# A change to a kernel

A Trainium2 kernel in raw Bass. Each change is traced through the code before it is run; then its result is given, and at the end why.

## The inputs

From the reference program:

~~~python
kernel_name = 'mk_conv_seq_d1_conv_nhwc128_78db3b'
~~~

The reference program's inputs, by name, type and shape:

~~~text
x: float32 [32, 56, 56, 128]
L0_conv_g1: float32 [128]
L0_conv_b1: float32 [128]
L0_conv_w_qkv: float32 [128, 384]
L0_conv_b_qkv: float32 [384]
L0_conv_w_proj: float32 [128, 128]
L0_conv_b_proj: float32 [128]
L0_conv_rel_table: float32 [169, 4]
L0_conv_g2: float32 [128]
L0_conv_b2: float32 [128]
L0_conv_w_fc1: float32 [128, 512]
L0_conv_b_fc1: float32 [512]
L0_conv_w_fc2: float32 [512, 128]
L0_conv_b_fc2: float32 [128]
~~~

## The kernel

This version passes the check below. Parts that the changes do not touch are left out, as marked.

~~~python
from contextlib import ExitStack
import numpy as np
import concourse.bass as bass
from concourse import mybir
F32 = mybir.dt.float32
ALU = mybir.AluOpType
ACT = mybir.ActivationFunctionType
AX_X = mybir.AxisListType.X
ROWS = COLS = 56
C = 128
HEADS = 4
HD = C // HEADS
WIN = 7
SHIFT = 3
N = WIN * WIN
HIDDEN = 4 * C
CHUNKS = HIDDEN // C
WINDOWS = COLS // WIN
PAIRS = WINDOWS // 2
HALF = 64
BANDS = 2
BAND = WINDOWS * N
STEP_ROWS = BANDS * WIN
STEPS = ROWS // STEP_ROWS
TOK = BANDS * COLS
TILES = WIN
STEP = TILES * TOK
IMG = ROWS * COLS
WHOLE = WINDOWS - 1
HEAD = WIN - SHIFT
FIRST = 4
HALVES = ((0, FIRST), (FIRST, TILES))
LOADS = [2, 2, 2, 3]
SCALE = float(HD) ** -0.5
EPS = 1e-5
PER_QKVO = 8
O_USE = (0, 1)
Q_USE, K_USE, V_USE = (2, 5), (3, 6), (4, 7)
BEFORE_STEP_0 = 6
class At:
    def __init__(self, img, s, attn=True, nxt=True, mlp=True):
        self.img, self.s = img, s
        self.attn, self.nxt, self.mlp = attn, nxt, mlp
    def count(self, per, k, d=0):
        return self.img * (STEPS * per) + ((self.s + d) * per + k)
    def slot(self, d=0):
        return (self.s + d) % STEPS
    def image(self, d=0):
        return self.img + (self.s + d) // STEPS
def wait(eng, sem, value):
    if isinstance(value, int) and value <= 0:
        return
    eng.wait_ge(sem, value)
def run_steps(eng, images, step):
    step(At(-1, STEPS - 1, attn=False, mlp=False))
    for s in range(STEPS):
        step(At(0, s, mlp=s > 0))
    if images > 2:
        with eng.Fori(1, images - 1) as img:
            for s in range(STEPS):
                step(At(img, s))
    for s in range(STEPS):
        step(At(images - 1, s, nxt=s < STEPS - 1))
    step(At(images, 0, attn=False, nxt=False))
def swin_block(nc, x, g1, b1, w_qkv, b_qkv, w_proj, b_proj, rel_flipped, g2, b2, w_fc1, b_fc1, w_fc2,
               b_fc2, mask, out):
    images = x.shape[0]
    with ExitStack() as ctx:
        def sb(name, shape, dt=F32):
            return ctx.enter_context(nc.sbuf_tensor(name, shape, dt))
        def sem(name):
            return ctx.enter_context(nc.semaphore(name))
        x_in = sb("x_in", [TOK, STEPS, TILES, C])
        stream = sb("stream", [TOK, STEPS, TILES, C])
        xn1 = sb("xn1", [TOK, TILES, C])
# ... lines 76 to 82 left out
        ve1 = sb("ve1", [TOK, TILES])
        ve2 = sb("ve2", [TOK, TILES])
        rstd1 = sb("rstd1", [TOK, TILES])
# ... lines 86 to 91 left out
        hT = sb("hT", [C, CHUNKS, STEP])
# ... lines 93 to 115 left out
        bias_h = sb("bias_h", [C, CHUNKS])
# ... lines 117 to 122 left out
        minus_half = sb("minus_half", [TOK, TILES])
        ident = sb("ident", [128, 128])
        psum = ctx.enter_context(nc.psum_tensor("psum", [128, 8, 512], F32))
        S_BANK, QKVO_BANK, TOK_BANK = 0, 4, 6
# ... lines 127 to 136 left out
        kd_filled = [sem(f"kd_filled{i}") for i in range(BANDS)]
# ... lines 138 to 142 left out
        var1_ready = sem("var1_ready")
        xn1_ready = sem("xn1_ready")
        scores_biased = sem("scores_biased")
        max_done = sem("max_done")
        scores_shifted = sem("scores_shifted")
        sum_done = sem("sum_done")
        inv_ready = sem("inv_ready")
        residual_added = sem("residual_added")
# ... lines 151 to 155 left out
        out_added = sem("out_added")
        x_biased = sem("x_biased")
        rstd1_ready = sem("rstd1_ready")
        probs_normed = sem("probs_normed")
        rstd2_ready = sem("rstd2_ready")
        x1_biased = sem("x1_biased")
        xT_made = sem("xT_made")
        qkvo_made = sem("qkvo_made")
        scores_made = sem("scores_made")
        probsT_made = sem("probsT_made")
        proj_made = sem("proj_made")
        x2T_made = sem("x2T_made")
        fc1_made = sem("fc1_made")
        fc2_made = sem("fc2_made")
        xT_copied = sem("xT_copied")
        qkvo_copied = sem("qkvo_copied")
        exp_done = sem("exp_done")
        probsT_copied = sem("probsT_copied")
        x2T_copied = sem("x2T_copied")
        gelu_done = sem("gelu_done")
        def qkvo_psum(use):
            return psum[:, QKVO_BANK + use % 2, :]
        def scores_psum(band):
            b = psum[:, S_BANK + 2 * band:S_BANK + 2 * band + 2, 0:2 * HEADS * N]
            return b.rearrange("p b (a n) -> p b a n", a=2)
        def tok_psum(use):
            return psum[:, TOK_BANK + use % 2, :]
        def qkvo_count(at, use, d=0):
            return at.count(PER_QKVO, BEFORE_STEP_0 + use + 1, d)
        X2T, FC1, FC2A, XT, FC2B, PROJ = 0, 2, 10, 11, 13, 14
        def token_pieces(s, dram, img, tile):
            pieces = []
            for band in range(BANDS):
                row = STEP_ROWS * s + WIN * band + SHIFT
                whole = min(WIN, ROWS - row)
                for first, t0, t1 in ((row, 0, whole), (0, whole, WIN)):
                    if t0 < t1:
                        rows = dram[img, first * COLS:(first + t1 - t0) * COLS, :]
                        pieces.append((rows.rearrange("(t p) c -> p t c", p=COLS),
                                       tile[COLS * band:COLS * (band + 1), t0:t1, :]))
            assert len(pieces) == LOADS[s]
            return pieces
        def dma_count(s, img):
            return img * (16 * LOADS[s]) + 16 * LOADS[s]
        def load_rel(eng, half):
            eng.wait_ge(rel_cleared, 1)
            for ni in range(WIN):
                for nj in range(WIN):
                    p = HALF * half + WIN * ni + nj
                    i0, j0 = WIN - 1 - ni, WIN - 1 - nj
                    eng.dma_start(rel[p:p + 1, :, :].rearrange("p h (i j) -> p h i j", i=WIN),
                                  rel_flipped[:, :, i0:i0 + WIN, j0:j0 + WIN]).then_inc(rel_loaded, 16)
        block = ctx.enter_context(nc.Block())
        @block.sync
        def _(sp):
            def load(img, s):
                for src, dst in token_pieces(s, x, img, x_in[:, s, :, :]):
                    sp.dma_start(dst, src).then_inc(x_loaded[s], 16)
            def store(img, s):
                for dst, src in token_pieces(s, out, img, stream[:, s, :, :]):
                    sp.dma_start(dst, src).then_inc(out_stored[s], 16)
            load(0, 0)
            for dst, src in ((wqkv[:, :], w_qkv), (vecs[:, 0:1], g1), (vecs[:, 1:2], b1), (vecs[:, 2:3], g2),
                             (vecs[:, 3:4], b2), (bqkv[:, :], b_qkv), (wproj[:, :], w_proj),
                             (wfc1_raw[:, :], w_fc1), (bfc1[:, :], b_fc1),
                             (wfc2[:, :, :], w_fc2.rearrange("(k p) n -> p k n", p=C)),
                             (brow_proj_in[:, :], b_proj.to_broadcast([TOK, C])),
                             (brow_fc2[:, :], b_fc2.to_broadcast([TOK, C])),
                             (mask_sb[:, :, :, :], mask)):
                sp.dma_start(dst, src).then_inc(weights_loaded, 16)
            load_rel(sp, 0)
            for s in range(1, STEPS):
                load(0, s)
            def fill_kd(at, band):
                wait(sp, qkvo_copied, qkvo_count(at, K_USE[band]))
                wait(sp, scores_made, at.count(2, band + 1))
                for h in range(HEADS):
                    rows = slice(HD * h, HD * (h + 1))
                    sp.dma_start(kd[rows, band, h, :], kT[rows, band, :]).then_inc(kd_filled[band], 16)
            def step(at):
                if at.attn and not (isinstance(at.img, int) and at.img == images - 1):
                    wait(sp, xn1_ready, at.count(2, 2))
                    wait(sp, x_biased, at.count(1, 1))
                    load(at.image(STEPS), at.slot())
                if at.mlp:
                    wait(sp, out_added, at.count(2, 2, -1))
                    store(at.image(-1), at.slot(-1))
                if at.nxt:
                    fill_kd(at, 0)
                    fill_kd(at, 1)
            run_steps(sp, images, step)
            for s in range(STEPS):
                sp.wait_ge(out_stored[s], dma_count(s, images - 1))
        @block.gpsimd
        def _(pool):
            pool.memset(ident[:, :], 0.0).then_inc(ident_zeroed, 1)
            pool.wait_ge(ident_zeroed, 1)
            pool.affine_select(out=ident[:, :], in_=ident[:, :], compare_op=ALU.not_equal, fill=1.0, base=0,
                               pattern=[[-1, 128]], channel_multiplier=1).then_inc(ident_ready, 1)
            pool.memset(minus_half[:, :], -0.5).then_inc(consts_ready, 1)
            pool.wait_ge(consts_ready, 2)
            pool.wait_ge(weights_loaded, 13 * 16)
            def step(at):
                if at.nxt:
                    wait(pool, x_loaded[at.slot(1)], dma_count(at.slot(1), at.image(1)))
                    before = at.image(1) - 1
                    wait(pool, out_stored[at.slot(1)],
                         0 if isinstance(before, int) and before < 0 else dma_count(at.slot(1), before))
                    pool.tensor_tensor(stream[:, at.slot(1), :, :], x_in[:, at.slot(1), :, :],
                                       brow_proj[:, :].unsqueeze(1).to_broadcast([TOK, TILES, C]),
                                       ALU.add).then_inc(x_biased, 1)
                    wait(pool, var1_ready, at.count(1, 1, 1))
                    pool.tensor_tensor(rstd1[:, :], ve1[:, :], minus_half[:, :], ALU.pow).then_inc(rstd1_ready, 1)
                if at.attn:
                    for band in range(BANDS):
                        wait(pool, inv_ready, at.count(2, band + 1))
                        p = probs[:, band, :, :, 0:N].rearrange("p a h m -> p (a h) m")
                        r = row_inv[:, band, :, :].rearrange("p a h -> p (a h)")
                        pool.tensor_tensor(p, p, r.unsqueeze(2).to_broadcast([128, PAIRS * HEADS, N]),
                                           ALU.mult).then_inc(probs_normed, 1)
                    wait(pool, var2_ready, at.count(1, 1))
                    pool.tensor_tensor(rstd2[:, :], ve2[:, :], minus_half[:, :], ALU.pow).then_inc(rstd2_ready, 1)
                    wait(pool, xn2_ready, at.count(2, 2))
                    pool.tensor_tensor(stream[:, at.slot(), :, :], stream[:, at.slot(), :, :],
                                       brow_fc2[:, :].unsqueeze(1).to_broadcast([TOK, TILES, C]),
                                       ALU.add).then_inc(x1_biased, 1)
            run_steps(pool, images, step)
        @block.scalar
        def _(act):
            load_rel(act, 1)
            act.wait_ge(weights_ready, 1)
            act.wait_ge(consts_ready, 2)
            def columns_shifted(image, windows, copy):
                last = windows[:, WHOLE, :, :]
                copy(image[:, :, SHIFT:SHIFT + WHOLE * WIN].rearrange("c i (w j) -> c w i j", j=WIN),
                     windows[:, 0:WHOLE, :, :])
                copy(image[:, :, COLS - HEAD:COLS], last[:, :, 0:HEAD])
                return copy(image[:, :, 0:SHIFT], last[:, :, HEAD:WIN])
            def exp(at, band, d=0):
                wait(act, scores_shifted, at.count(2, band + 1, d))
                wait(act, probsT_made, at.count(4, 2 * band + 2, d - 1))
                act.activation(probs[:, band, :, :, 0:N].rearrange("p a h m -> p (a h) m"),
                               scores[:, band, :, :, :].rearrange("p a h m -> p (a h) m"), ACT.Exp).then_inc(exp_done, 1)
            def copy_probsT(at, band):
                for f in range(2):
                    wait(act, probsT_made, at.count(4, 2 * band + f + 1))
                    act.activation(probsT[:, band, 2 * f:2 * f + 2, :, :].rearrange("p a q n -> p (a q n)"),
                                   psum[:, S_BANK + 2 * band + f, :], ACT.Copy).then_inc(probsT_copied, 1)
            def copy_o(at, band):
                use = O_USE[band]
                wait(act, qkvo_made, qkvo_count(at, use))
                windows = qkvo_psum(use)[:, 0:BAND].rearrange("c (w i j) -> c w i j", i=WIN, j=WIN)
                columns_shifted(oT[:, :, band, :], windows,
                                lambda image, win: act.activation(image, win, ACT.Copy)).then_inc(qkvo_copied, 1)
            def copy_x(h):
                t0, t1 = HALVES[h]
                for band in range(BANDS):
                    rows = tok_psum(XT + h)[:, 0:(t1 - t0) * TOK].rearrange("c (t b j) -> c t b j", b=BANDS, j=COLS)
                    windows = xT[:, band, :, :].rearrange("c w (i j) -> c w i j", j=WIN)
                    last = columns_shifted(rows[:, :, band, :], windows[:, :, t0:t1, :],
                                           lambda image, win: act.activation(win, image, ACT.Copy))
                return last
            def copy_qkv(at, band):
                wait(act, kd_filled[band], at.count(16 * HEADS, 16 * HEADS))
                for use, dst, bias in ((Q_USE[band], qT, bias_q), (K_USE[band], kT, bias_k)):
                    wait(act, qkvo_made, qkvo_count(at, use))
                    act.activation(dst[:, band, :], qkvo_psum(use)[:, 0:BAND], ACT.Identity,
                                   bias=bias[:, :]).then_inc(qkvo_copied, 1)
                use = V_USE[band]
                wait(act, qkvo_made, qkvo_count(at, use))
                for hp in range(2):
                    p = slice(HALF * hp, HALF * hp + N)
                    v = qkvo_psum(use)[p, :].rearrange("m (w q d) -> m w q d", w=WINDOWS, q=2)
                    last = act.activation(vd[p, band, :, :, hp, :], v, ACT.Copy)
                last.then_inc(qkvo_copied, 1)
            def step(at):
                if at.mlp:
                    for h, (t0, t1) in enumerate(HALVES):
                        wait(act, x2T_made, at.count(2, h + 1, -1))
                        act.activation(x2T[:, t0 * TOK:t1 * TOK], tok_psum(X2T + h)[:, 0:(t1 - t0) * TOK],
                                       ACT.Copy).then_inc(x2T_copied, 1)
                    for n in range(BANDS * CHUNKS):
                        band, chunk = divmod(n, CHUNKS)
                        wait(act, fc1_made, at.count(BANDS * CHUNKS, n + 1, -1))
                        act.activation(hT[:, chunk, band * BAND:(band + 1) * BAND], tok_psum(FC1 + n)[:, 0:BAND],
                                       ACT.Gelu, bias=bias_h[:, chunk:chunk + 1]).then_inc(gelu_done, 1)
                if at.attn:
                    exp(at, 1)
                    copy_probsT(at, 0)
                    copy_o(at, 0)
                    copy_probsT(at, 1)
                if at.nxt:
                    for h in range(2):
                        wait(act, xT_made, at.count(2, h + 1, 1))
                        copy_x(h).then_inc(xT_copied, 1)
                if at.attn:
                    copy_o(at, 1)
                if at.nxt:
                    copy_qkv(at, 0)
                    copy_qkv(at, 1)
                    exp(at, 0, 1)
            run_steps(act, images, step)
        @block.vector
        def _(dve):
# ... lines 360 to 375 left out
            dve.tensor_tensor(bias_v[:, :], made[:, 2:3], bqkv[:, 2:3], ALU.add)
            dve.tensor_tensor(bias_h[:, :], made[:, 3:3 + CHUNKS], bfc1[:, :], ALU.add).then_inc(bias_v_ready, 1)
            dve.wait_ge(bias_v_ready, 1)
            dve.tensor_copy(bias_v_wide[:, :], bias_v[:, 0:1].to_broadcast([C, TOK])).then_inc(bias_v_ready, 1)
# ... lines 380 to 388 left out
            def raw_stats(src, raw, t0, t1):
                for t in range(t0, t1):
                    last = dve.bn_stats(raw[:, t, :], src[:, t, :])
                return last
            def mean_var(raw, part, mean, ve, raw_done, parts_done, stats_done, ready, n):
                mean0, mean1 = raw[:, :, 1], raw[:, :, 4]
                wait(dve, raw_done, n)
                dve.tensor_tensor(part[:, 0, :], mean0, mean1, ALU.add)
                dve.tensor_tensor(part[:, 1, :], mean0, mean1, ALU.subtract)
                dve.scalar_tensor_tensor(part[:, 2, :], raw[:, :, 2], C * EPS, raw[:, :, 5], ALU.add,
                                         ALU.add).then_inc(parts_done, 1)
                wait(dve, parts_done, n)
                dve.tensor_scalar(mean[:, :], part[:, 0, :], 0.5, None, ALU.mult)
                dve.scalar_tensor_tensor(part[:, 3, :], part[:, 1, :], 0.25, part[:, 1, :], ALU.mult,
                                         ALU.mult).then_inc(stats_done, 1)
                wait(dve, stats_done, n)
                dve.scalar_tensor_tensor(ve[:, :], part[:, 2, :], 1.0 / C, part[:, 3, :], ALU.mult,
                                         ALU.add).then_inc(ready, 1)
            def normalise(dst, src, mean, rstd, ready):
                for t0, t1 in HALVES:
                    for t in range(t0, t1):
                        last = dve.tensor_scalar(dst[:, t, :], src[:, t, :], mean[:, t:t + 1], rstd[:, t:t + 1],
                                                 ALU.subtract, ALU.mult)
                    last.then_inc(ready, 1)
            def shift_scores(at, band, d=0):
                sc = scores[:, band, :, :, :].rearrange("p (b a) h m -> p b (a h m)", b=2)
                rows = scores[:, band, :, :, :].rearrange("p a h m -> p (a h) m")
                mx = row_max[:, band, :, :].rearrange("p a h -> p (a h)")
                last_band = int(at.s == STEPS - 1 and band == BANDS - 1)
                wait(dve, scores_made, at.count(2, band + 1, d))
                wait(dve, exp_done, at.count(2, band + 1, d - 1))
                dve.tensor_tensor(sc, scores_psum(band).rearrange("p b a n -> p b (a n)"),
                                  bias_rel[:, last_band, :, :, :].rearrange("p (b a) h m -> p b (a h m)", b=2),
                                  ALU.add).then_inc(scores_biased, 1)
                wait(dve, scores_biased, at.count(2, band + 1, d))
                dve.tensor_reduce(mx, rows, AX_X, ALU.max).then_inc(max_done, 1)
                wait(dve, max_done, at.count(2, band + 1, d))
                dve.tensor_tensor(rows, rows, mx.unsqueeze(2).to_broadcast([128, HEADS * PAIRS, N]),
                                  ALU.subtract).then_inc(scores_shifted, 1)
            def inverse_sums(at, band):
                p = probs[:, band, :, :, 0:N].rearrange("p a h m -> p (a h) m")
                s = row_sum[:, band, :, :].rearrange("p a h -> p (a h)")
                r = row_inv[:, band, :, :].rearrange("p a h -> p (a h)")
                wait(dve, exp_done, at.count(2, band + 1))
                dve.tensor_reduce(s, p, AX_X, ALU.add).then_inc(sum_done, 1)
                wait(dve, sum_done, at.count(2, band + 1))
                dve.reciprocal(r, s).then_inc(inv_ready, 1)
            def add_to_stream(slot, use, h):
                t0, t1 = HALVES[h]
                s = stream[:, slot, t0:t1, :].rearrange("p t c -> p (t c)")
                return dve.tensor_tensor(s, tok_psum(use)[0:TOK, 0:(t1 - t0) * C], s, ALU.add)
            def step(at):
                if at.attn:
                    inverse_sums(at, 0)
                if at.nxt:
                    wait(dve, x_loaded[at.slot(1)], dma_count(at.slot(1), at.image(1)))
                    wait(dve, xn1_ready, at.count(2, 2))
                    raw_stats(x_in[:, at.slot(1), :, :], raw1, 0, TILES).then_inc(raw1_done, 1)
                    mean_var(raw1, part1, mean1, ve1, raw1_done, parts1_done, stats1_done, var1_ready,
                             at.count(1, 1, 1))
                if at.attn:
                    shift_scores(at, 1)
                if at.nxt:
                    wait(dve, rstd1_ready, at.count(1, 1, 1))
                    wait(dve, xT_made, at.count(2, 2))
                    normalise(xn1, x_in[:, at.slot(1), :, :], mean1, rstd1, xn1_ready)
                if at.mlp:
                    wait(dve, x1_biased, at.count(1, 1, -1))
                    wait(dve, fc2_made, at.count(2, 1, -1))
                    add_to_stream(at.slot(-1), FC2A, 0).then_inc(out_added, 1)
                if at.attn:
                    inverse_sums(at, 1)
                if at.mlp:
                    wait(dve, fc2_made, at.count(2, 2, -1))
                    add_to_stream(at.slot(-1), FC2B, 1).then_inc(out_added, 1)
                if at.attn:
                    wait(dve, x_biased, at.count(1, 1))
                    for h in range(2):
                        wait(dve, proj_made, at.count(2, h + 1))
                        add_to_stream(at.slot(), PROJ + h, h).then_inc(residual_added, 1)
                    for h, (t0, t1) in enumerate(HALVES):
                        wait(dve, residual_added, at.count(2, h + 1))
                        last = raw_stats(stream[:, at.slot(), :, :], raw2, t0, t1)
                    last.then_inc(raw2_done, 1)
                    mean_var(raw2, part2, mean2, ve2, raw2_done, parts2_done, stats2_done, var2_ready, at.count(1, 1))
                    wait(dve, rstd2_ready, at.count(1, 1))
                    wait(dve, x2T_made, at.count(2, 2, -1))
                    normalise(xn2, stream[:, at.slot(), :, :], mean2, rstd2, xn2_ready)
                if at.nxt:
                    shift_scores(at, 0, 1)
            run_steps(dve, images, step)
        @block.tensor
        def _(pe):
# ... lines 482 to 490 left out
            pe.matmul(psum[0:TOK, QKVO_BANK + 1, 0:C], bias_v_wide[:, :], wproj[:, :], start=True,
                      stop=True).then_inc(brow_product, 1)
            pe.wait_ge(weights_ready, 2)
            pe.wait_ge(ident_ready, 1)
            pe.wait_ge(consts_ready, 2)
            def score_pair(band, pair):
                for w in range(2):
                    cols = slice((2 * pair + w) * N, (2 * pair + w + 1) * N)
                    last = pe.matmul(scores_psum(band)[HALF * w:HALF * w + N, pair // 2, pair % 2, :],
                                     qT[:, band, cols], kd[:, band, :, cols], start=True, stop=True)
                if pair == PAIRS - 1:
                    last.then_inc(scores_made, 1)
            def transpose_tiles(src, use, h):
                t0, t1 = HALVES[h]
                for t in range(t0, t1):
                    last = pe.transpose(tok_psum(use)[:, (t - t0) * TOK:(t - t0 + 1) * TOK], src[:, t, :],
                                        ident[0:TOK, 0:TOK])
                return last
            def transpose_probs(at, band):
                wait(pe, probs_normed, at.count(2, band + 1))
                for f in range(2):
                    for n in range(4):
                        pair, hq = 2 * f + n // 2, n % 2
                        last = pe.transpose(psum[:, S_BANK + 2 * band + f, 128 * n:128 * (n + 1)],
                                            probs[:, band, pair, 2 * hq:2 * hq + 2, :].rearrange("p h m -> p (h m)"),
                                            ident[:, :])
                    last.then_inc(probsT_made, 1)
            def attend(at, band):
                wait(pe, probsT_copied, at.count(4, 2 * band + 2))
                wait(pe, qkvo_copied, qkvo_count(at, V_USE[band], -1))
                for w in range(WINDOWS):
                    for hq in range(2):
                        last = pe.matmul(qkvo_psum(O_USE[band])[HALF * hq:HALF * (hq + 1), w * N:(w + 1) * N],
                                         vd[:, band, w, hq, :, :].rearrange("m p d -> m (p d)"),
                                         probsT[:, band, w // 2, hq, HALF * (w % 2):HALF * (w % 2) + N],
                                         start=True, stop=True)
                last.then_inc(qkvo_made, 1)
            def make_qk(at, band):
                wait(pe, xT_copied, at.count(2, 2, 1))
                for use, w in ((Q_USE[band], wq), (K_USE[band], wk)):
                    wait(pe, qkvo_copied, qkvo_count(at, use - 2))
                    pe.matmul(qkvo_psum(use)[:, 0:BAND], w[:, :], xT[:, band, :, :].rearrange("c w n -> c (w n)"),
                              start=True, stop=True).then_inc(qkvo_made, 1)
            def value_pair(band, pair):
                use = V_USE[band]
                for w in (2 * pair, 2 * pair + 1):
                    for hp in range(2):
                        last = pe.matmul(qkvo_psum(use)[HALF * hp:HALF * hp + N, w * HALF:(w + 1) * HALF],
                                         xT[:, band, w, :], wv[:, hp, :, :].rearrange("c q d -> c (q d)"),
                                         start=True, stop=True)
                if pair == PAIRS - 1:
                    last.then_inc(qkvo_made, 1)
            def project(at, h):
                t0, t1 = HALVES[h]
                for t in range(t0, t1):
                    last = pe.matmul(tok_psum(PROJ + h)[0:TOK, (t - t0) * C:(t - t0 + 1) * C],
                                     oT[:, t, :, :].rearrange("c b j -> c (b j)"), wproj[:, :], start=True, stop=True)
                last.then_inc(proj_made, 1)
            def make_hidden(at, n):
                band, chunk = divmod(n, CHUNKS)
                if n < 2:
                    wait(pe, x2T_copied, at.count(2, n + 1, -1))
                else:
                    wait(pe, gelu_done, at.count(BANDS * CHUNKS, n - 1, -1))
                pe.matmul(tok_psum(FC1 + n)[:, 0:BAND], wfc1[:, chunk * C:(chunk + 1) * C],
                          x2T[:, band * BAND:(band + 1) * BAND], start=True, stop=True).then_inc(fc1_made, 1)
            def make_out(at, use, h):
                t0, t1 = HALVES[h]
                for t in range(t0, t1):
                    for chunk in range(CHUNKS):
                        last = pe.matmul(tok_psum(use)[0:TOK, (t - t0) * C:(t - t0 + 1) * C],
                                         hT[:, chunk, t * TOK:(t + 1) * TOK], wfc2[:, chunk, :],
                                         start=chunk == 0, stop=chunk == CHUNKS - 1)
                last.then_inc(fc2_made, 1)
            def step(at):
                if at.mlp:
                    for h in range(2):
                        wait(pe, xn2_ready, at.count(2, h + 1, -1))
                        wait(pe, residual_added, at.count(2, h + 1, -1))
                        transpose_tiles(xn2, X2T + h, h).then_inc(x2T_made, 1)
                if at.attn:
                    wait(pe, kd_filled[1], at.count(16 * HEADS, 16 * HEADS))
                    wait(pe, probsT_copied, at.count(4, 4, -1))
                for n in range(CHUNKS):
                    if at.attn:
                        score_pair(1, n)
                    if at.mlp:
                        make_hidden(at, n)
                if at.mlp:
                    for n in range(CHUNKS, BANDS * CHUNKS):
                        make_hidden(at, n)
                if at.attn:
                    transpose_probs(at, 0)
                if at.mlp:
                    wait(pe, gelu_done, at.count(BANDS * CHUNKS, BANDS * CHUNKS, -1))
                    make_out(at, FC2A, 0)
                if at.attn:
                    attend(at, 0)
                    transpose_probs(at, 1)
                if at.nxt:
                    wait(pe, xn1_ready, at.count(2, 1, 1))
                    transpose_tiles(xn1, XT, 0).then_inc(xT_made, 1)
                    wait(pe, xn1_ready, at.count(2, 2, 1))
                    wait(pe, out_added, at.count(2, 1, -1))
                    transpose_tiles(xn1, XT + 1, 1).then_inc(xT_made, 1)
                if at.mlp:
                    if at.nxt:
                        wait(pe, xT_copied, at.count(2, 1, 1))
                    make_out(at, FC2B, 1)
                if at.attn:
                    attend(at, 1)
                if at.nxt:
                    make_qk(at, 0)
                if at.attn:
                    wait(pe, qkvo_copied, qkvo_count(at, O_USE[1]))
                    if at.nxt:
                        wait(pe, xT_copied, at.count(2, 2, 1))
                    wait(pe, out_added, at.count(2, 1, -1))
                    project(at, 0)
                    wait(pe, out_added, at.count(2, 2, -1))
                    project(at, 1)
                if at.nxt:
                    wait(pe, qkvo_copied, qkvo_count(at, V_USE[0] - 2))
                    for pair in range(PAIRS):
                        value_pair(0, pair)
                    make_qk(at, 1)
                    wait(pe, qkvo_copied, qkvo_count(at, V_USE[1] - 2))
                    wait(pe, kd_filled[0], at.count(16 * HEADS, 16 * HEADS, 1))
                    wait(pe, probsT_copied, at.count(4, 2))
                    for pair in range(PAIRS):
                        value_pair(1, pair)
                        score_pair(0, pair)
            run_steps(pe, images, step)
def window_mask():
    part = np.zeros((2, WIN), np.int64)
    part[1, WIN - SHIFT:] = 1
    full = np.zeros((128, 2, PAIRS, N), np.float32)
    for last_band in range(2):
        for w in range(WINDOWS):
            region = (2 * part[last_band][:, None] + part[int(w == WINDOWS - 1)][None, :]).reshape(-1)
            differ = region[:, None] != region[None, :]
            p0 = HALF * (w % 2)
            full[p0:p0 + N, last_band, w // 2, :] = np.where(differ, -100.0, 0.0)
    return full
def kernel(x, L0_conv_g1, L0_conv_b1, L0_conv_w_qkv, L0_conv_b_qkv, L0_conv_w_proj, L0_conv_b_proj,
# ... lines 636 to 662 left out
    for name, a in laid.items():
        arrays[f"in_{name}"] = np.ascontiguousarray(a)
        aps.append(nc.dram_tensor(f"in_{name}", a.shape, F32, kind="ExternalInput").ap())
    aps.append(nc.dram_tensor("out", (shape[0], IMG, C), F32, kind="ExternalOutput").ap())
# ... lines 667 to 670 left out
~~~

## The check

Each version is built for the chip and then run in the instruction-level simulator with its race detector on. The run must end, and the outputs must be finite and agree with the reference within bounds. A version can fail by a data race, a semaphore race, a deadlock, NaN or inf, wrong values, a read of memory that it has not written, or a refusal by the build. The simulator fills memory that was never written with NaN and refuses most reads of bytes that still belong to an earlier tile.

## Change 1, to the kernel above

~~~diff
--- before.py
+++ after.py
@@ -35,12 +35,12 @@
 EPS = 1e-5
 PER_QKVO = 8
 O_USE = (0, 1)
-Q_USE, K_USE, V_USE = (2, 5), (3, 6), (4, 7)
+Q_USE, K_USE, V_USE = (2, 4), (3, 5), (6, 7)
 BEFORE_STEP_0 = 6
 class At:
-    def __init__(self, img, s, attn=True, nxt=True, mlp=True):
+    def __init__(self, img, s, attn=True, nxt=True, hidden=True, mlp_out=True):
         self.img, self.s = img, s
-        self.attn, self.nxt, self.mlp = attn, nxt, mlp
+        self.attn, self.nxt, self.hidden, self.mlp_out = attn, nxt, hidden, mlp_out
     def count(self, per, k, d=0):
         return self.img * (STEPS * per) + ((self.s + d) * per + k)
     def slot(self, d=0):
@@ -52,9 +52,9 @@
         return
     eng.wait_ge(sem, value)
 def run_steps(eng, images, step):
-    step(At(-1, STEPS - 1, attn=False, mlp=False))
+    step(At(-1, STEPS - 1, attn=False, hidden=False, mlp_out=False))
     for s in range(STEPS):
-        step(At(0, s, mlp=s > 0))
+        step(At(0, s, hidden=s > 0, mlp_out=s > 1))
     if images > 2:
         with eng.Fori(1, images - 1) as img:
             for s in range(STEPS):
@@ -62,6 +62,7 @@
     for s in range(STEPS):
         step(At(images - 1, s, nxt=s < STEPS - 1))
     step(At(images, 0, attn=False, nxt=False))
+    step(At(images, 1, attn=False, nxt=False, hidden=False))
 def swin_block(nc, x, g1, b1, w_qkv, b_qkv, w_proj, b_proj, rel_flipped, g2, b2, w_fc1, b_fc1, w_fc2,
                b_fc2, mask, out):
     images = x.shape[0]
@@ -182,7 +183,7 @@
             return psum[:, TOK_BANK + use % 2, :]
         def qkvo_count(at, use, d=0):
             return at.count(PER_QKVO, BEFORE_STEP_0 + use + 1, d)
-        X2T, FC1, FC2A, XT, FC2B, PROJ = 0, 2, 10, 11, 13, 14
+        FC2, X2T, FC1, XT, PROJ = 0, 2, 4, 12, 14
         def token_pieces(s, dram, img, tile):
             pieces = []
             for band in range(BANDS):
@@ -237,9 +238,9 @@
                     wait(sp, xn1_ready, at.count(2, 2))
                     wait(sp, x_biased, at.count(1, 1))
                     load(at.image(STEPS), at.slot())
-                if at.mlp:
-                    wait(sp, out_added, at.count(2, 2, -1))
-                    store(at.image(-1), at.slot(-1))
+                if at.mlp_out:
+                    wait(sp, out_added, at.count(2, 2, -2))
+                    store(at.image(-2), at.slot(-2))
                 if at.nxt:
                     fill_kd(at, 0)
                     fill_kd(at, 1)
@@ -264,8 +265,6 @@
                     pool.tensor_tensor(stream[:, at.slot(1), :, :], x_in[:, at.slot(1), :, :],
                                        brow_proj[:, :].unsqueeze(1).to_broadcast([TOK, TILES, C]),
                                        ALU.add).then_inc(x_biased, 1)
-                    wait(pool, var1_ready, at.count(1, 1, 1))
-                    pool.tensor_tensor(rstd1[:, :], ve1[:, :], minus_half[:, :], ALU.pow).then_inc(rstd1_ready, 1)
                 if at.attn:
                     for band in range(BANDS):
                         wait(pool, inv_ready, at.count(2, band + 1))
@@ -273,6 +272,10 @@
                         r = row_inv[:, band, :, :].rearrange("p a h -> p (a h)")
                         pool.tensor_tensor(p, p, r.unsqueeze(2).to_broadcast([128, PAIRS * HEADS, N]),
                                            ALU.mult).then_inc(probs_normed, 1)
+                if at.nxt:
+                    wait(pool, var1_ready, at.count(1, 1, 1))
+                    pool.tensor_tensor(rstd1[:, :], ve1[:, :], minus_half[:, :], ALU.pow).then_inc(rstd1_ready, 1)
+                if at.attn:
                     wait(pool, var2_ready, at.count(1, 1))
                     pool.tensor_tensor(rstd2[:, :], ve2[:, :], minus_half[:, :], ALU.pow).then_inc(rstd2_ready, 1)
                     wait(pool, xn2_ready, at.count(2, 2))
@@ -291,9 +294,9 @@
                      windows[:, 0:WHOLE, :, :])
                 copy(image[:, :, COLS - HEAD:COLS], last[:, :, 0:HEAD])
                 return copy(image[:, :, 0:SHIFT], last[:, :, HEAD:WIN])
-            def exp(at, band, d=0):
-                wait(act, scores_shifted, at.count(2, band + 1, d))
-                wait(act, probsT_made, at.count(4, 2 * band + 2, d - 1))
+            def exp(at, band):
+                wait(act, scores_shifted, at.count(2, band + 1))
+                wait(act, probsT_made, at.count(4, 2 * band + 2, -1))
                 act.activation(probs[:, band, :, :, 0:N].rearrange("p a h m -> p (a h) m"),
                                scores[:, band, :, :, :].rearrange("p a h m -> p (a h) m"), ACT.Exp).then_inc(exp_done, 1)
             def copy_probsT(at, band):
@@ -315,12 +318,13 @@
                     last = columns_shifted(rows[:, :, band, :], windows[:, :, t0:t1, :],
                                            lambda image, win: act.activation(win, image, ACT.Copy))
                 return last
-            def copy_qkv(at, band):
+            def copy_qk(at, band):
                 wait(act, kd_filled[band], at.count(16 * HEADS, 16 * HEADS))
                 for use, dst, bias in ((Q_USE[band], qT, bias_q), (K_USE[band], kT, bias_k)):
                     wait(act, qkvo_made, qkvo_count(at, use))
                     act.activation(dst[:, band, :], qkvo_psum(use)[:, 0:BAND], ACT.Identity,
                                    bias=bias[:, :]).then_inc(qkvo_copied, 1)
+            def copy_v(at, band):
                 use = V_USE[band]
                 wait(act, qkvo_made, qkvo_count(at, use))
                 for hp in range(2):
@@ -328,22 +332,31 @@
                     v = qkvo_psum(use)[p, :].rearrange("m (w q d) -> m w q d", w=WINDOWS, q=2)
                     last = act.activation(vd[p, band, :, :, hp, :], v, ACT.Copy)
                 last.then_inc(qkvo_copied, 1)
+            def gelu(at, n):
+                band, chunk = divmod(n, CHUNKS)
+                wait(act, fc1_made, at.count(BANDS * CHUNKS, n + 1, -1))
+                act.activation(hT[:, chunk, band * BAND:(band + 1) * BAND], tok_psum(FC1 + n)[:, 0:BAND],
+                               ACT.Gelu, bias=bias_h[:, chunk:chunk + 1]).then_inc(gelu_done, 1)
             def step(at):
-                if at.mlp:
+                if at.attn:
+                    exp(at, 0)
+                    exp(at, 1)
+                if at.hidden:
                     for h, (t0, t1) in enumerate(HALVES):
                         wait(act, x2T_made, at.count(2, h + 1, -1))
                         act.activation(x2T[:, t0 * TOK:t1 * TOK], tok_psum(X2T + h)[:, 0:(t1 - t0) * TOK],
                                        ACT.Copy).then_inc(x2T_copied, 1)
-                    for n in range(BANDS * CHUNKS):
-                        band, chunk = divmod(n, CHUNKS)
-                        wait(act, fc1_made, at.count(BANDS * CHUNKS, n + 1, -1))
-                        act.activation(hT[:, chunk, band * BAND:(band + 1) * BAND], tok_psum(FC1 + n)[:, 0:BAND],
-                                       ACT.Gelu, bias=bias_h[:, chunk:chunk + 1]).then_inc(gelu_done, 1)
-                if at.attn:
-                    exp(at, 1)
-                    copy_probsT(at, 0)
-                    copy_o(at, 0)
-                    copy_probsT(at, 1)
+                for band in range(BANDS):
+                    if at.hidden:
+                        gelu(at, 4 * band)
+                        gelu(at, 4 * band + 1)
+                    if at.attn:
+                        copy_probsT(at, band)
+                    if at.hidden:
+                        gelu(at, 4 * band + 2)
+                        gelu(at, 4 * band + 3)
+                    if at.attn and band == 0:
+                        copy_o(at, 0)
                 if at.nxt:
                     for h in range(2):
                         wait(act, xT_made, at.count(2, h + 1, 1))
@@ -351,9 +364,10 @@
                 if at.attn:
                     copy_o(at, 1)
                 if at.nxt:
-                    copy_qkv(at, 0)
-                    copy_qkv(at, 1)
-                    exp(at, 0, 1)
+                    copy_qk(at, 0)
+                    copy_qk(at, 1)
+                    copy_v(at, 0)
+                    copy_v(at, 1)
             run_steps(act, images, step)
         @block.vector
         def _(dve):
@@ -410,19 +424,19 @@
                         last = dve.tensor_scalar(dst[:, t, :], src[:, t, :], mean[:, t:t + 1], rstd[:, t:t + 1],
                                                  ALU.subtract, ALU.mult)
                     last.then_inc(ready, 1)
-            def shift_scores(at, band, d=0):
+            def shift_scores(at, band):
                 sc = scores[:, band, :, :, :].rearrange("p (b a) h m -> p b (a h m)", b=2)
                 rows = scores[:, band, :, :, :].rearrange("p a h m -> p (a h) m")
                 mx = row_max[:, band, :, :].rearrange("p a h -> p (a h)")
                 last_band = int(at.s == STEPS - 1 and band == BANDS - 1)
-                wait(dve, scores_made, at.count(2, band + 1, d))
-                wait(dve, exp_done, at.count(2, band + 1, d - 1))
+                wait(dve, scores_made, at.count(2, band + 1))
+                wait(dve, exp_done, at.count(2, band + 1, -1))
                 dve.tensor_tensor(sc, scores_psum(band).rearrange("p b a n -> p b (a n)"),
                                   bias_rel[:, last_band, :, :, :].rearrange("p (b a) h m -> p b (a h m)", b=2),
                                   ALU.add).then_inc(scores_biased, 1)
-                wait(dve, scores_biased, at.count(2, band + 1, d))
+                wait(dve, scores_biased, at.count(2, band + 1))
                 dve.tensor_reduce(mx, rows, AX_X, ALU.max).then_inc(max_done, 1)
-                wait(dve, max_done, at.count(2, band + 1, d))
+                wait(dve, max_done, at.count(2, band + 1))
                 dve.tensor_tensor(rows, rows, mx.unsqueeze(2).to_broadcast([128, HEADS * PAIRS, N]),
                                   ALU.subtract).then_inc(scores_shifted, 1)
             def inverse_sums(at, band):
@@ -439,28 +453,24 @@
                 return dve.tensor_tensor(s, tok_psum(use)[0:TOK, 0:(t1 - t0) * C], s, ALU.add)
             def step(at):
                 if at.attn:
+                    shift_scores(at, 0)
+                    shift_scores(at, 1)
                     inverse_sums(at, 0)
+                    inverse_sums(at, 1)
+                if at.mlp_out:
+                    wait(dve, x1_biased, at.count(1, 1, -2))
+                    for h in range(2):
+                        wait(dve, fc2_made, at.count(2, h + 1, -2))
+                        add_to_stream(at.slot(-2), FC2 + h, h).then_inc(out_added, 1)
                 if at.nxt:
                     wait(dve, x_loaded[at.slot(1)], dma_count(at.slot(1), at.image(1)))
                     wait(dve, xn1_ready, at.count(2, 2))
                     raw_stats(x_in[:, at.slot(1), :, :], raw1, 0, TILES).then_inc(raw1_done, 1)
                     mean_var(raw1, part1, mean1, ve1, raw1_done, parts1_done, stats1_done, var1_ready,
                              at.count(1, 1, 1))
-                if at.attn:
-                    shift_scores(at, 1)
-                if at.nxt:
                     wait(dve, rstd1_ready, at.count(1, 1, 1))
                     wait(dve, xT_made, at.count(2, 2))
                     normalise(xn1, x_in[:, at.slot(1), :, :], mean1, rstd1, xn1_ready)
-                if at.mlp:
-                    wait(dve, x1_biased, at.count(1, 1, -1))
-                    wait(dve, fc2_made, at.count(2, 1, -1))
-                    add_to_stream(at.slot(-1), FC2A, 0).then_inc(out_added, 1)
-                if at.attn:
-                    inverse_sums(at, 1)
-                if at.mlp:
-                    wait(dve, fc2_made, at.count(2, 2, -1))
-                    add_to_stream(at.slot(-1), FC2B, 1).then_inc(out_added, 1)
                 if at.attn:
                     wait(dve, x_biased, at.count(1, 1))
                     for h in range(2):
@@ -474,8 +484,6 @@
                     wait(dve, rstd2_ready, at.count(1, 1))
                     wait(dve, x2T_made, at.count(2, 2, -1))
                     normalise(xn2, stream[:, at.slot(), :, :], mean2, rstd2, xn2_ready)
-                if at.nxt:
-                    shift_scores(at, 0, 1)
             run_steps(dve, images, step)
         @block.tensor
         def _(pe):
@@ -493,13 +501,13 @@
             pe.wait_ge(weights_ready, 2)
             pe.wait_ge(ident_ready, 1)
             pe.wait_ge(consts_ready, 2)
-            def score_pair(band, pair):
-                for w in range(2):
-                    cols = slice((2 * pair + w) * N, (2 * pair + w + 1) * N)
-                    last = pe.matmul(scores_psum(band)[HALF * w:HALF * w + N, pair // 2, pair % 2, :],
+            def make_scores(band):
+                for w in range(WINDOWS):
+                    half, pair = HALF * (w % 2), w // 2
+                    cols = slice(w * N, (w + 1) * N)
+                    last = pe.matmul(scores_psum(band)[half:half + N, pair // 2, pair % 2, :],
                                      qT[:, band, cols], kd[:, band, :, cols], start=True, stop=True)
-                if pair == PAIRS - 1:
-                    last.then_inc(scores_made, 1)
+                last.then_inc(scores_made, 1)
             def transpose_tiles(src, use, h):
                 t0, t1 = HALVES[h]
                 for t in range(t0, t1):
@@ -531,15 +539,14 @@
                     wait(pe, qkvo_copied, qkvo_count(at, use - 2))
                     pe.matmul(qkvo_psum(use)[:, 0:BAND], w[:, :], xT[:, band, :, :].rearrange("c w n -> c (w n)"),
                               start=True, stop=True).then_inc(qkvo_made, 1)
-            def value_pair(band, pair):
+            def make_values(band):
                 use = V_USE[band]
-                for w in (2 * pair, 2 * pair + 1):
+                for w in range(WINDOWS):
                     for hp in range(2):
                         last = pe.matmul(qkvo_psum(use)[HALF * hp:HALF * hp + N, w * HALF:(w + 1) * HALF],
                                          xT[:, band, w, :], wv[:, hp, :, :].rearrange("c q d -> c (q d)"),
                                          start=True, stop=True)
-                if pair == PAIRS - 1:
-                    last.then_inc(qkvo_made, 1)
+                last.then_inc(qkvo_made, 1)
             def project(at, h):
                 t0, t1 = HALVES[h]
                 for t in range(t0, t1):
@@ -554,72 +561,64 @@
                     wait(pe, gelu_done, at.count(BANDS * CHUNKS, n - 1, -1))
                 pe.matmul(tok_psum(FC1 + n)[:, 0:BAND], wfc1[:, chunk * C:(chunk + 1) * C],
                           x2T[:, band * BAND:(band + 1) * BAND], start=True, stop=True).then_inc(fc1_made, 1)
-            def make_out(at, use, h):
+            def make_out(at, h):
+                if at.hidden:
+                    wait(pe, residual_added, at.count(2, h + 1, -1))
                 t0, t1 = HALVES[h]
                 for t in range(t0, t1):
                     for chunk in range(CHUNKS):
-                        last = pe.matmul(tok_psum(use)[0:TOK, (t - t0) * C:(t - t0 + 1) * C],
+                        last = pe.matmul(tok_psum(FC2 + h)[0:TOK, (t - t0) * C:(t - t0 + 1) * C],
                                          hT[:, chunk, t * TOK:(t + 1) * TOK], wfc2[:, chunk, :],
                                          start=chunk == 0, stop=chunk == CHUNKS - 1)
                 last.then_inc(fc2_made, 1)
             def step(at):
-                if at.mlp:
+                if at.attn:
+                    for band in range(BANDS):
+                        wait(pe, kd_filled[band], at.count(16 * HEADS, 16 * HEADS))
+                        wait(pe, probsT_copied, at.count(4, 2 * band + 2, -1))
+                        make_scores(band)
+                if at.mlp_out:
+                    wait(pe, gelu_done, at.count(BANDS * CHUNKS, BANDS * CHUNKS, -2))
+                    make_out(at, 0)
+                    make_out(at, 1)
+                if at.hidden:
                     for h in range(2):
                         wait(pe, xn2_ready, at.count(2, h + 1, -1))
-                        wait(pe, residual_added, at.count(2, h + 1, -1))
+                        wait(pe, out_added, at.count(2, h + 1, -2))
                         transpose_tiles(xn2, X2T + h, h).then_inc(x2T_made, 1)
-                if at.attn:
-                    wait(pe, kd_filled[1], at.count(16 * HEADS, 16 * HEADS))
-                    wait(pe, probsT_copied, at.count(4, 4, -1))
-                for n in range(CHUNKS):
+                for band in range(BANDS):
+                    if at.hidden:
+                        make_hidden(at, 4 * band)
+                        make_hidden(at, 4 * band + 1)
                     if at.attn:
-                        score_pair(1, n)
-                    if at.mlp:
-                        make_hidden(at, n)
-                if at.mlp:
-                    for n in range(CHUNKS, BANDS * CHUNKS):
-                        make_hidden(at, n)
-                if at.attn:
-                    transpose_probs(at, 0)
-                if at.mlp:
-                    wait(pe, gelu_done, at.count(BANDS * CHUNKS, BANDS * CHUNKS, -1))
-                    make_out(at, FC2A, 0)
-                if at.attn:
-                    attend(at, 0)
-                    transpose_probs(at, 1)
-                if at.nxt:
-                    wait(pe, xn1_ready, at.count(2, 1, 1))
-                    transpose_tiles(xn1, XT, 0).then_inc(xT_made, 1)
-                    wait(pe, xn1_ready, at.count(2, 2, 1))
-                    wait(pe, out_added, at.count(2, 1, -1))
-                    transpose_tiles(xn1, XT + 1, 1).then_inc(xT_made, 1)
-                if at.mlp:
-                    if at.nxt:
-                        wait(pe, xT_copied, at.count(2, 1, 1))
-                    make_out(at, FC2B, 1)
+                        transpose_probs(at, band)
+                    if at.hidden:
+                        make_hidden(at, 4 * band + 2)
+                        make_hidden(at, 4 * band + 3)
+                    if at.attn and band == 0:
+                        attend(at, 0)
+                if at.nxt:
+                    for h in range(2):
+                        wait(pe, xn1_ready, at.count(2, h + 1, 1))
+                        wait(pe, gelu_done, at.count(BANDS * CHUNKS, BANDS * CHUNKS - 1 + h, -1))
+                        transpose_tiles(xn1, XT + h, h).then_inc(xT_made, 1)
                 if at.attn:
                     attend(at, 1)
                 if at.nxt:
                     make_qk(at, 0)
+                    make_qk(at, 1)
                 if at.attn:
                     wait(pe, qkvo_copied, qkvo_count(at, O_USE[1]))
-                    if at.nxt:
-                        wait(pe, xT_copied, at.count(2, 2, 1))
-                    wait(pe, out_added, at.count(2, 1, -1))
-                    project(at, 0)
-                    wait(pe, out_added, at.count(2, 2, -1))
-                    project(at, 1)
-                if at.nxt:
-                    wait(pe, qkvo_copied, qkvo_count(at, V_USE[0] - 2))
-                    for pair in range(PAIRS):
-                        value_pair(0, pair)
-                    make_qk(at, 1)
-                    wait(pe, qkvo_copied, qkvo_count(at, V_USE[1] - 2))
-                    wait(pe, kd_filled[0], at.count(16 * HEADS, 16 * HEADS, 1))
-                    wait(pe, probsT_copied, at.count(4, 2))
-                    for pair in range(PAIRS):
-                        value_pair(1, pair)
-                        score_pair(0, pair)
+                    for h in range(2):
+                        if at.nxt:
+                            wait(pe, xT_copied, at.count(2, h + 1, 1))
+                        else:
+                            wait(pe, gelu_done, at.count(BANDS * CHUNKS, BANDS * CHUNKS - 1 + h, -1))
+                        project(at, h)
+                if at.nxt:
+                    for band in range(BANDS):
+                        wait(pe, qkvo_copied, qkvo_count(at, V_USE[band] - 2))
+                        make_values(band)
             run_steps(pe, images, step)
 def window_mask():
     part = np.zeros((2, WIN), np.int64)
~~~

### Trace

1. The hunks in order:
 - V/Q/K uses renumbered: Q=(2,4), K=(3,5), V=(6,7).
 - `mlp` is split into `hidden` (d=-1) and `mlp_out` (d=-2), with an extra step `At(images, 1, ...)`.
 - Token-bank uses are now FC2=0, X2T=2, FC1=4, XT=12, PROJ=14.
 - SP stores slot -2.
 - Pool moves the rstd1 `pow` after the probability scaling.
 - ACT runs both exps first, interleaves gelu with copies, and splits `copy_qk` from `copy_v`.
 - DVE starts with both shifts and both inverse sums, then the FC2 add, then the x_in statistics.
 - PE makes whole-band scores first, then FC2, X2T, FC1 mixed with attention, XT, QK, projection and values.

2. QKVO order and counts. PE issues O0, O1, Q0, K0, Q1, K1, V0, V1, and ACT copies in that same order (`copy_o` 0 and 1, `copy_qk` 0 and 1, `copy_v` 0 and 1). In the prologue At(-1,3), `qkvo_count` is -32+24+6+use+1 = use-1, so uses 2..7 give 1..6, matching six increments. Banks alternate 4,5. Each QK or V use waits for use-2 to be copied. O0 waits for V0 of the step before (bank 4) and O1 for V1 (bank 5). The renumbering holds.

3. Could scores read stale qT, kd or vd? `make_scores(band)` waits `kd_filled[band]` at 64 for step (0,0). The fill waited for K's copy, which comes after Q's on ACT's FIFO. Overwriting qT needs `qkvo_made` for Q of this step, issued after this step's scores, and the Trainium skill's TensorE page says matmuls complete in program order. kT is guarded by `wait(act, kd_filled[band], ...)`, and kd by `scores_made`. vd is rewritten only after values are made, behind both attends on PE. Closed.

4. Bank 6 (h=0) and bank 7 (h=1) over a middle step:
 - FC2 follows PROJ of the step before: `wait(pe, residual_added, at.count(2, h + 1, -1))`.
 - X2T follows FC2: `out_added` at d=-2.
 - FC1 n=0,1 waits `x2T_copied`; n>=2 waits gelu n-2 (count n-1).
 - XT follows FC1 n=6,7: gelu counts 7 and 8.
 - PROJ follows XT: `xT_copied` h+1.
 All are closed by use%2.

5. The same banks at the edges. In step (0,0) XT finds the prologue's XT in the bank, and the gelu wait is negative and skipped. Prologue `make_qk` already waited `xT_copied` at 2, so both banks are drained. In (0,1) there is no FC2, and the X2T transposes no longer wait `residual_added`; is PROJ of (0,0) drained? `xn2_ready` comes after DVE waited `residual_added` for both halves, so it is. In (images-1,3) there is no XT, and `project` takes the `else` with gelu 7 and 8. In (images,1) `make_out` skips `residual_added`; the bank held FC1 n=6,7, and PE waits gelu_done at images*32+(1-2)*8+8 = images*32, the full total. Closed.

6. hT now lives one step longer. Gelu in step `at` writes hT for at-1 while `make_out` reads hT of at-2. Each gelu waits `fc1_made`, and PE issues all `make_out` matmuls before X2T and FC1 of that step, in order. x2T is likewise rewritten only after `x2T_made`, behind the earlier FC1 matmuls.

7. stream lives in four slots. In one step Pool writes slot+1, DVE and Pool work on slot 0, slot -1 is idle, and DVE and the store use slot -2. Slot+1 is slot-3, whose store was issued in SP's step at-1. Pool waits `out_stored[at.slot(1)]` for image(1)-1, so the overwrite is ordered. At step (1,0) the slot is 1, held by (0,1), stored in step (0,3). That store waits only on DVE's step (0,3), so no cycle arises. Slot -2's add waits `x1_biased` at d=-2.

8. Final stores. (images,0) stores slot 2 of image images-1, and (images,1) has (1-2)%4=3 and image images-1. `out_added` and `fc2_made` are waited at images*8, the totals; `x1_biased` at images*4. In image 0, FC2 starts at s=2 for slot 0 and s=3 for slot 1. No step is missed or doubled, for images=2 as well.

9. Deadlock walk, middle step. PE scores need only earlier-step work. DVE shifts 0 and 1, ACT exps 0 and 1, then DVE sums. Then `make_out` needs gelu of at-2, done in ACT's step at-1. DVE adds, and X2T follows. FC1 0,1 need the x2T copies; transpose 0 needs Pool's product, which no longer sits behind var1. FC1 2 and 3 need gelu 0 and 1, and attend 0 needs `copy_probsT` 0, which ACT runs before gelu 2. FC1 4 needs gelu 2; ACT's `copy_o(0)` needs attend 0, issued before FC1 4. XT then needs DVE's xn1, whose rstd1 Pool gives after both products. ACT does copy_x and `copy_o(1)`; PE does attend 1 and QK. `make_qk(1)` needs `copy_qk(0)`, whose kd fill belongs to step at-1. Projection, then DVE's residual work. No cycle.

10. Attention buffers. exp waits `probsT_made` at -1 before rewriting probs; DVE waits `exp_done` at -1 before rewriting scores; score banks wait `probsT_copied` at -1. probsT is rewritten after this step's transpose, which PE issues after the earlier attend. row_inv: DVE rewrites it after `exp_done`, which follows `probsT_made`, which follows Pool's last read. Partitions 49..63 of the score banks are read on the first step; what fills them is in left-out setup, and the banks read are the same as before.

11. DVE statistics. Rewriting mean1 waits `xn1_ready`. Rewriting mean2 comes after `proj_made`, behind PE's wait on `xn2_ready` of the step before. rstd1 is rewritten after var1_ready, again after `xn1_ready`. oT: `copy_o` needs this step's attend, behind the previous `project`. Loads into x_in still wait `xn1_ready` and `x_biased`. Closed.

12. Operands keep their shapes and engines, and no buffer grows. Left-out lines in kernel and setup are not touched by the change. No fault was found. The riskiest new access is X2T into bank 6 in (0,1), closed by `xn2_ready` following `wait(dve, residual_added, ...)`; next is hT's longer life, closed by PE order. The forecast is a pass.

Verdict before the run: it passes the check (chance of passing: 93 in 100).

### Result

The version passed the check.

## Why change 1 passed

A near version deadlocked:

~~~text
DeadlockException: Deadlock detected!
simulate(): machine quiescent with 42 timeline(s) still parked — deadlock:
  core 0 I-2896: parked on SemWait { wait: SyncWait { sync_type: semaphore, id: 149, ant_name: Some("fc2_made"), wait_mode: sem_ge_imm, wait_value: Some(255), wait_reg: None }, receive_overhead_ns: 7 }
  core 0 I-469: parked on SemWait { wait: SyncWait { sync_type: semaphore, id: 136, ant_name: Some("out_added"), wait_mode: sem_ge_imm, wait_value: Some(256), wait_reg: None }, receive_overhead_ns: 0 }
[cut]
~~~

From that version to this one:

~~~diff
--- before.py
+++ after.py
@@ -563,5 +563,6 @@
                           x2T[:, band * BAND:(band + 1) * BAND], start=True, stop=True).then_inc(fc1_made, 1)
             def make_out(at, h):
-                wait(pe, residual_added, at.count(2, h + 1, -1))
+                if at.hidden:
+                    wait(pe, residual_added, at.count(2, h + 1, -1))
                 t0, t1 = HALVES[h]
                 for t in range(t0, t1):
~~~

The easiest place to break is the added drain step `step(At(images, 1, attn=False, nxt=False, hidden=False))`. `make_out` guards the token bank against the previous step's projection with `wait(pe, residual_added, at.count(2, h + 1, -1))`. In the drain step that asks for images\*8 + (1-1)\*2 + h + 1, which is images\*8 + 1 for h=0. `residual_added` is raised only under `if at.attn:`, twice per real step, so it ends at images\*8. The line `if at.hidden:` skips the wait there. The skipped guard is not needed: no projection ran in the step before, and the bank's last user, FC1, is drained by the `gelu_done` wait at images\*32.

The near version waits unconditionally. Its message shows a wait for `fc2_made` at 255 and one for `out_added` at 256. With images=32 these are the last step's values: 256 + (1-2)\*2 + 1 = 255 for DVE's first add, and 256 for SP's final store. PE was likely parked on `residual_added` at 257, one above the total of 256; that line is cut from the message. The deciding rule comes from the code: a wait must not exceed the sum of increments ever made.

On a chip. No chip run of this version is shown, and a pass in the simulator leaves that open.

The trace in hindsight. The forecast was right. Step 5 decided it: it noted that `make_out` skips `residual_added` in (images,1) and that `gelu_done` at images\*32 drains the bank. It gave the skip as bank safety and did not say the unguarded wait would ask for images\*8 + 1 against a total of images\*8. Step 8 recounted the other drain waits correctly: images\*8 for `fc2_made` and `out_added`, images\*4 for `x1_biased`.
Step 5 has one false detail, "the gelu wait is negative and skipped": in (0,0) the values are -8+7 = -1 and -8+8 = 0; both are skipped, since `wait` returns at `value <= 0`.
Step 10 rested on left-out setup for partitions 49 to 63; the pass settles that in the simulator only.

To carry over. When a change deepens a software pipeline and adds a drain step, compute each wait in that step and compare it with the total its semaphore ever reaches. Where a wait is dropped there, name the other wait that drains the same bank.
